# Moving the store and prefetch of the residual row tiles within the chunk loop, with a shorter drain

A Trainium2 kernel in Tile, reviewed for correctness before it was run.

## The reference

~~~python
import numpy as np
import jax
import jax.numpy as jnp
def _softmax(x, axis=-1):
    return jax.nn.softmax(x, axis=axis)
def _gelu(x):
    return jax.nn.gelu(x, approximate=True)
def _silu(x):
    return jax.nn.silu(x)
def _sigmoid(x):
    return jax.nn.sigmoid(x)
def _layernorm(x, axis=-1, eps=1e-05):
    m = jnp.mean(x, axis=axis, keepdims=True)
    v = jnp.var(x, axis=axis, keepdims=True)
    return (x - m) / jnp.sqrt(v + eps)
def _scatter_add(tgt, idx, src, axis=0):
    return tgt.at[idx].add(src)
def _segment_sum(src, seg, n):
    return jax.ops.segment_sum(src, seg, n)
kernel_name = 'mk_seq_preln_d1_jaxref_r4_762ed8'
def setup_inputs(seed: int=0):
    np.random.seed(seed)
    _w = jnp.asarray
    def _L0_attn_setup():
        import jax, jax.numpy as jnp
        import numpy as np
        D_MODEL = 256
        D_STATE = 64
        D_CONV = 4
        EXPAND = 2
        HEADDIM = 64
        NGROUPS = 1
        D_INNER = EXPAND * D_MODEL
        NHEADS = D_INNER // HEADDIM
        CONV_CH = D_INNER + 2 * NGROUPS * D_STATE
        D_PROJ = 2 * D_INNER + 2 * NGROUPS * D_STATE + NHEADS
        B_SZ, L_SEQ = (2, 256)
        def _silu(v):
            return v * jax.nn.sigmoid(v)
        def _mamba2(x, Win, convw, convb, dtb, Alog, Dsk, normw, Wout):
            b, l, _ = x.shape
            zxbcdt = x @ Win
            z, xBC, dt = jnp.split(zxbcdt, [D_INNER, D_INNER + CONV_CH], axis=-1)
            xBC = jax.lax.conv_general_dilated(xBC, convw, window_strides=(1,), padding=[(D_CONV - 1, 0)], dimension_numbers=('NLC', 'LIO', 'NLC'), feature_group_count=CONV_CH) + convb
            xBC = _silu(xBC)
            xs, Bm, Cm = jnp.split(xBC, [D_INNER, D_INNER + NGROUPS * D_STATE], axis=-1)
            xs = xs.reshape(b, l, NHEADS, HEADDIM)
            dt = jax.nn.softplus(dt + dtb)
            A = -jnp.exp(Alog)
            dA = jnp.exp(dt * A)
            def step(h, inp):
                dA_t, dt_t, B_t, C_t, x_t = inp
                dBx = jnp.einsum('bh,bn,bhp->bhpn', dt_t, B_t, x_t)
                h = dA_t[:, :, None, None] * h + dBx
                y = jnp.einsum('bn,bhpn->bhp', C_t, h)
                return (h, y)
            h0 = jnp.zeros((b, NHEADS, HEADDIM, D_STATE), x.dtype)
            inps = (jnp.transpose(dA, (1, 0, 2)), jnp.transpose(dt, (1, 0, 2)), jnp.transpose(Bm, (1, 0, 2)), jnp.transpose(Cm, (1, 0, 2)), jnp.transpose(xs, (1, 0, 2, 3)))
            _, ys = jax.lax.scan(step, h0, inps)
            y = jnp.transpose(ys, (1, 0, 2, 3)) + Dsk[None, None, :, None] * xs
            y = y.reshape(b, l, D_INNER)
            y = y * _silu(z)
            y = y * jax.lax.rsqrt(jnp.mean(y * y, axis=-1, keepdims=True) + 1e-05) * normw
            return y @ Wout
        key = jax.random.key(seed)
        ks = jax.random.split(key, 24)
        s = 0.02
        def direction(k0):
            kk = jax.random.split(k0, 8)
            return dict(Win=jax.random.normal(kk[0], (D_MODEL, D_PROJ), jnp.float32) * s, convw=jax.random.normal(kk[1], (D_CONV, 1, CONV_CH), jnp.float32) * 0.1, convb=jnp.zeros((CONV_CH,), jnp.float32), dtb=jnp.log(jnp.expm1(jax.random.uniform(kk[2], (NHEADS,), jnp.float32, 0.001, 0.1))), Alog=jnp.log(jax.random.uniform(kk[3], (NHEADS,), jnp.float32, 1.0, 16.0)), Dsk=jnp.ones((NHEADS,), jnp.float32), normw=jnp.ones((D_INNER,), jnp.float32), Wout=jax.random.normal(kk[4], (D_INNER, D_MODEL), jnp.float32) * s)
        f = direction(ks[0])
        bw = direction(ks[1])
        return {'x': jax.random.normal(ks[2], (B_SZ, L_SEQ, D_MODEL), jnp.float32), 'fWin': f['Win'], 'fconvw': f['convw'], 'fconvb': f['convb'], 'fdtb': f['dtb'], 'fAlog': f['Alog'], 'fD': f['Dsk'], 'fnormw': f['normw'], 'fWout': f['Wout'], 'bWin': bw['Win'], 'bconvw': bw['convw'], 'bconvb': bw['convb'], 'bdtb': bw['dtb'], 'bAlog': bw['Alog'], 'bD': bw['Dsk'], 'bnormw': bw['normw'], 'bWout': bw['Wout'], 'Wo': jax.random.normal(ks[3], (2 * D_MODEL, D_MODEL), jnp.float32) * s, 'bo': jnp.zeros((D_MODEL,), jnp.float32)}
    _L0_attn_in = _L0_attn_setup()
    def _L0_ffn_setup():
        import jax, jax.numpy as jnp
        import numpy as np
        key = jax.random.key(seed)
        k1, k2, k3, k4, k5 = jax.random.split(key, 5)
        d_in, d_out, r = (256, 256, 32)
        x = jax.random.normal(k1, (8, 2048, d_in), dtype=jnp.float32)
        W = jax.random.normal(k2, (d_out, d_in), dtype=jnp.float32) * (1.0 / np.sqrt(d_in))
        b = jax.random.normal(k3, (d_out,), dtype=jnp.float32) * 0.01
        V_r = jax.random.normal(k4, (d_in, r), dtype=jnp.float32) * (1.0 / np.sqrt(d_in))
        C = jax.random.normal(k5, (d_out, r), dtype=jnp.float32) * (1.0 / np.sqrt(r))
        return {'x': x, 'W': W, 'b': b, 'V_r': V_r, 'C': C}
    _L0_ffn_in = _L0_ffn_setup()
    _d = {'L0_attn_x': _L0_attn_in['x'], 'L0_attn_fWin': _L0_attn_in['fWin'], 'L0_attn_fconvw': _L0_attn_in['fconvw'], 'L0_attn_fconvb': _L0_attn_in['fconvb'], 'L0_attn_fdtb': _L0_attn_in['fdtb'], 'L0_attn_fAlog': _L0_attn_in['fAlog'], 'L0_attn_fD': _L0_attn_in['fD'], 'L0_attn_fnormw': _L0_attn_in['fnormw'], 'L0_attn_fWout': _L0_attn_in['fWout'], 'L0_attn_bWin': _L0_attn_in['bWin'], 'L0_attn_bconvw': _L0_attn_in['bconvw'], 'L0_attn_bconvb': _L0_attn_in['bconvb'], 'L0_attn_bdtb': _L0_attn_in['bdtb'], 'L0_attn_bAlog': _L0_attn_in['bAlog'], 'L0_attn_bD': _L0_attn_in['bD'], 'L0_attn_bnormw': _L0_attn_in['bnormw'], 'L0_attn_bWout': _L0_attn_in['bWout'], 'L0_attn_Wo': _L0_attn_in['Wo'], 'L0_attn_bo': _L0_attn_in['bo'], 'L0_ffn_W': _L0_ffn_in['W'], 'L0_ffn_b': _L0_ffn_in['b'], 'L0_ffn_V_r': _L0_ffn_in['V_r'], 'L0_ffn_C': _L0_ffn_in['C']}
    _x0 = _d['L0_attn_x']
    _d['L0_attn_x'] = jax.random.normal(jax.random.fold_in(jax.random.key(seed), 1), (8, 512, 256), dtype=_x0.dtype)
    del _x0
    return _d
def reference(L0_attn_x, L0_attn_fWin, L0_attn_fconvw, L0_attn_fconvb, L0_attn_fdtb, L0_attn_fAlog, L0_attn_fD, L0_attn_fnormw, L0_attn_fWout, L0_attn_bWin, L0_attn_bconvw, L0_attn_bconvb, L0_attn_bdtb, L0_attn_bAlog, L0_attn_bD, L0_attn_bnormw, L0_attn_bWout, L0_attn_Wo, L0_attn_bo, L0_ffn_W, L0_ffn_b, L0_ffn_V_r, L0_ffn_C):
    def _L0_attn_ref(x, fWin, fconvw, fconvb, fdtb, fAlog, fD, fnormw, fWout, bWin, bconvw, bconvb, bdtb, bAlog, bD, bnormw, bWout, Wo, bo):
        import jax, jax.numpy as jnp
        import numpy as np
        D_MODEL = 256
        D_STATE = 64
        D_CONV = 4
        EXPAND = 2
        HEADDIM = 64
        NGROUPS = 1
        D_INNER = EXPAND * D_MODEL
        NHEADS = D_INNER // HEADDIM
        CONV_CH = D_INNER + 2 * NGROUPS * D_STATE
        D_PROJ = 2 * D_INNER + 2 * NGROUPS * D_STATE + NHEADS
        B_SZ, L_SEQ = (2, 256)
        def _silu(v):
            return v * jax.nn.sigmoid(v)
        def _mamba2(x, Win, convw, convb, dtb, Alog, Dsk, normw, Wout):
            b, l, _ = x.shape
            zxbcdt = x @ Win
            z, xBC, dt = jnp.split(zxbcdt, [D_INNER, D_INNER + CONV_CH], axis=-1)
            xBC = jax.lax.conv_general_dilated(xBC, convw, window_strides=(1,), padding=[(D_CONV - 1, 0)], dimension_numbers=('NLC', 'LIO', 'NLC'), feature_group_count=CONV_CH) + convb
            xBC = _silu(xBC)
            xs, Bm, Cm = jnp.split(xBC, [D_INNER, D_INNER + NGROUPS * D_STATE], axis=-1)
            xs = xs.reshape(b, l, NHEADS, HEADDIM)
            dt = jax.nn.softplus(dt + dtb)
            A = -jnp.exp(Alog)
            dA = jnp.exp(dt * A)
            def step(h, inp):
                dA_t, dt_t, B_t, C_t, x_t = inp
                dBx = jnp.einsum('bh,bn,bhp->bhpn', dt_t, B_t, x_t)
                h = dA_t[:, :, None, None] * h + dBx
                y = jnp.einsum('bn,bhpn->bhp', C_t, h)
                return (h, y)
            h0 = jnp.zeros((b, NHEADS, HEADDIM, D_STATE), x.dtype)
            inps = (jnp.transpose(dA, (1, 0, 2)), jnp.transpose(dt, (1, 0, 2)), jnp.transpose(Bm, (1, 0, 2)), jnp.transpose(Cm, (1, 0, 2)), jnp.transpose(xs, (1, 0, 2, 3)))
            _, ys = jax.lax.scan(step, h0, inps)
            y = jnp.transpose(ys, (1, 0, 2, 3)) + Dsk[None, None, :, None] * xs
            y = y.reshape(b, l, D_INNER)
            y = y * _silu(z)
            y = y * jax.lax.rsqrt(jnp.mean(y * y, axis=-1, keepdims=True) + 1e-05) * normw
            return y @ Wout
        out_fwd = _mamba2(x, fWin, fconvw, fconvb, fdtb, fAlog, fD, fnormw, fWout)
        x_rev = jnp.flip(x, axis=1)
        out_rev = _mamba2(x_rev, bWin, bconvw, bconvb, bdtb, bAlog, bD, bnormw, bWout)
        out_rev = jnp.flip(out_rev, axis=1)
        out = jnp.concatenate([out_fwd, out_rev], axis=-1) @ Wo + bo
        return out
    def _L0_ffn_ref(x, W, b, V_r, C):
        import jax, jax.numpy as jnp
        import numpy as np
        base = jnp.einsum('bsd,od->bso', x, W) + b
        correction = jnp.einsum('bsr,or->bso', jnp.einsum('bsd,dr->bsr', x, V_r), C)
        return base + correction
    x = L0_attn_x
    x = x + _L0_attn_ref(_layernorm(x, axis=-1), L0_attn_fWin, L0_attn_fconvw, L0_attn_fconvb, L0_attn_fdtb, L0_attn_fAlog, L0_attn_fD, L0_attn_fnormw, L0_attn_fWout, L0_attn_bWin, L0_attn_bconvw, L0_attn_bconvb, L0_attn_bdtb, L0_attn_bAlog, L0_attn_bD, L0_attn_bnormw, L0_attn_bWout, L0_attn_Wo, L0_attn_bo)
    x = x + _L0_ffn_ref(_layernorm(x, axis=-1), L0_ffn_W, L0_ffn_b, L0_ffn_V_r, L0_ffn_C)
    return x
_drawn_inputs = setup_inputs
def setup_inputs(seed=0):
    import zlib
    import numpy as np
    out = dict(_drawn_inputs(seed))
    spreads = {'L0_attn_fconvb': (0.0, 0.1),
     'L0_attn_fD': (1.0, 0.2),
     'L0_attn_fnormw': (1.0, 0.2),
     'L0_attn_bconvb': (0.0, 0.1),
     'L0_attn_bD': (1.0, 0.2),
     'L0_attn_bnormw': (1.0, 0.2),
     'L0_attn_bo': (0.0, 0.1)}
    factors = {'L0_attn_fdtb': 8.0,
     'L0_attn_fAlog': 8.0,
     'L0_attn_bdtb': 8.0,
     'L0_attn_bAlog': 8.0,
     'L0_ffn_b': 8.0}
    for name, (base, spread) in spreads.items():
        noise = np.random.default_rng([zlib.crc32(name.encode()), seed]).standard_normal(out[name].shape)
        drawn = base * np.exp(spread * noise) if base else spread * noise
        out[name] = jnp.asarray(drawn.astype(out[name].dtype))
    for name, factor in factors.items():
        out[name] = (out[name] * factor).astype(out[name].dtype)
    return out
~~~

## The kernel before

This version deadlocked:

~~~text
DeadlockException: Deadlock detected!
Tile x1_7_3_6178 (needed by I-6179, InstDMACopy from kernel.py::484) is waiting for a slot of tag 'x1' of pool 'outp' (bufs=4); all of that tag's slots are held by x1_6_3_5871, x1_7_0_6176, x1_7_1_6025, x1_7_2_6027.
If the tiles on a line above must be live at the same time, raise bufs= for their tag or give some of them another tag.
  line 787, in kernel: with tile.TileContext(nc) as tc:
~~~

~~~python
from contextlib import ExitStack
import concourse.bass as bass
import concourse.tile as tile
from concourse import mybir
from concourse.masks import make_identity
from concourse._compat import with_exitstack
F32 = mybir.dt.float32
AF = mybir.ActivationFunctionType
ALU = mybir.AluOpType
PSUM = bass.MemoryType.PSUM
DRAM = bass.MemoryType.DRAM
P = 128
NB, L, DM = 8, 512, 256
NC = L // P
DI = 512
NS = 64
NH, HD = 8, 64
NK = DM // P
NBLK = DI // P
DPROJ = 2 * DI + 2 * NS + NH
XBC0, DT0 = DI, 2 * DI + 2 * NS
NSG = 2
R = 32
EPS = 1e-5
LOG1P_TERMS = 9
@with_exitstack
def tile_bimamba_ffn(
    ctx: ExitStack,
    tc: tile.TileContext,
    x: bass.AP,
    win: bass.AP,
    conv: bass.AP,
    heads: bass.AP,
    normw: bass.AP,
    wout_t: bass.AP,
    wo: bass.AP,
    bo: bass.AP,
    w_t: bass.AP,
    b_ffn: bass.AP,
    v_t: bass.AP,
    c_t: bass.AP,
    out: bass.AP,
):
    nc = tc.nc
    traced = nc.cur_bb.bb.instructions
    pinned = {"upto": len(traced)}
    def pin():
        for i in traced[pinned["upto"]:]:
            if i.engine in pinned:
                tc.add_manual_dep(
                    i, pinned[i.engine].name,
                    mybir.DependencyInfo(mybir.DependencyClass.NoSync, mybir.DependencyReason.DATA),
                    reason="order",
                )
            pinned[i.engine] = i
        pinned["upto"] = len(traced)
    pe, dve, act, pool, sp = nc.tensor, nc.vector, nc.scalar, nc.gpsimd, nc.sync
    const = ctx.enter_context(tc.tile_pool(name="const", bufs=1))
    dram = ctx.enter_context(tc.tile_pool(name="dram", bufs=2, space=DRAM))
    p_seed = ctx.enter_context(tc.tile_pool(name="p_seed", bufs=1, space=PSUM))
    p_proj = ctx.enter_context(tc.tile_pool(name="p_proj", bufs=3, space=PSUM))
    p_tr = ctx.enter_context(tc.tile_pool(name="p_tr", bufs=2, space=PSUM))
    p_y = ctx.enter_context(tc.tile_pool(name="p_y", bufs=2, space=PSUM))
    xin = ctx.enter_context(tc.tile_pool(name="xin", bufs=2))
    seqp = ctx.enter_context(tc.tile_pool(name="seq", bufs=2))
    small = ctx.enter_context(tc.tile_pool(name="small", bufs=2))
    convp = ctx.enter_context(tc.tile_pool(name="conv", bufs=2))
    chp = ctx.enter_context(tc.tile_pool(name="chunk", bufs=2))
    outp = ctx.enter_context(tc.tile_pool(name="outp", bufs=2))
    def ps(p, shape, name):
        return p.tile(shape, F32, name=name, tag=p.name)
    xt = {}
    def load(b, chunks=1):
        xt[b] = xin.tile([P, NC, DM], F32, name=f"x_{b}", tag="x")
        for c in range(0, NC, NC // chunks):
            cs = slice(c, c + NC // chunks)
            sp.dma_start(out=xt[b][:, cs], in_=x[b].rearrange("(c p) d -> p c d", p=P)[:, cs])
    win_sb = const.tile([P, 2, NK, DT0], F32, name="win_sb")
    wdt = const.tile([P, NK, 184], F32, name="wdt")
    conv_sb = const.tile([P, 2, NBLK + 1, 5], F32, name="conv_sb")
    normw_sb = const.tile([P, 2, NBLK], F32, name="normw_sb")
    bo_sb = const.tile([P, DM], F32, name="bo_sb")
    bf_sb = const.tile([P, DM], F32, name="bf_sb")
    dcol = const.tile([P, 2, NBLK], F32, name="dcol")
    dtb_col = const.tile([P, 1], F32, name="dtb_col")
    a_col = const.tile([P, 1], F32, name="a_col")
    def load_win(d, cols):
        sp.dma_start(out=win_sb[:, d, :, cols], in_=win[d].rearrange("(k p) n -> p k n", p=P)[:, :, cols])
    load(0, NC)
    for d in range(2):
        act.dma_start(out=conv_sb[:, d], in_=conv[d].rearrange("(k p) j -> p k j", p=P))
    load_win(0, slice(XBC0, DT0))
    load(1)
    load_win(1, slice(XBC0, DT0))
    pool.memset(wdt, 0.0)
    for d in range(2):
        act.dma_start(
            out=wdt[:, :, 56 + 64 * d:64 + 64 * d],
            in_=win[d].rearrange("(k p) n -> p k n", p=P)[:, :, DT0:DT0 + NH],
        )
        rows = slice(d * 64, (d + 1) * 64)
        for to, j in ((dtb_col, 0), (a_col, 1)):
            act.dma_start(
                out=to[rows, :], in_=heads[j, d].unsqueeze(0).unsqueeze(2).to_broadcast([NC * NSG, NH, 1])
            )
    for d in range(2):
        load_win(d, slice(0, XBC0))
    for d in range(2):
        sp.dma_start(out=normw_sb[:, d], in_=normw[d].rearrange("(k p) -> p k", p=P))
        for two in range(2):
            sp.dma_start(
                out=dcol[two * HD:(two + 1) * HD, d, :],
                in_=heads[2, d].rearrange("(k two) -> two k", two=2)[two:two + 1, :].to_broadcast([HD, NBLK]),
            )
    ident = const.tile([P, P], F32, name="ident")
    make_identity(nc, ident)
    seed = p_seed.tile([P, NC * P], F32, name="seed")
    ones = const.tile([P, 1], F32, name="ones")
    pool.memset(ones, 1.0)
    zeros = const.tile([P, P], F32, name="zeros")
    pool.memset(zeros, 0.0)
    neghalf = const.tile([P, NC], F32, name="neghalf")
    pool.memset(neghalf, -0.5)
    samed = const.tile([P, P], F32, name="samed")
    pool.memset(samed, 0.0)
    pool.memset(samed[:64, :64], 1.0)
    pool.memset(samed[64:, 64:], 1.0)
    fold = const.tile([P, 64], F32, name="fold")
    pool.tensor_tensor(fold, ident[:, :64], ident[:, 64:], ALU.add)
    cbd = []
    for i in range(2):
        cbd.append(const.tile([P, NC, 2, P], F32, name=f"cbd{i}"))
        pool.memset(cbd[i], 0.0)
    wy = const.tile([P, 2, NBLK, DM], F32, name="wy")
    wf = const.tile([P, NK, DM], F32, name="wf")
    staged = {}
    def load_weights():
        for d in range(2):
            wot = chp.tile([P, NK, DI], F32, name=f"wot{d}", tag="lam", bufs=6)
            sp.dma_start(out=wot, in_=wout_t[d].rearrange("(k p) n -> p k n", p=P))
            wo_sb = chp.tile([P, NK, DM], F32, name=f"wo_sb{d}", tag="yg", bufs=12)
            sp.dma_start(out=wo_sb, in_=wo[d * DM:(d + 1) * DM].rearrange("(k p) n -> p k n", p=P))
            staged[d] = wot, wo_sb
        wt_sb = chp.tile([P, NK, DM], F32, name="wt_sb", tag="yg", bufs=12)
        sp.dma_start(out=wt_sb, in_=w_t.rearrange("(k p) n -> p k n", p=P))
        vt_sb = outp.tile([R, DM], F32, name="vt_sb", tag="xh2")
        sp.dma_start(out=vt_sb, in_=v_t)
        ct_sb = outp.tile([R, DM], F32, name="ct_sb", tag="xh2")
        sp.dma_start(out=ct_sb, in_=c_t)
        staged["ffn"] = wt_sb, vt_sb, ct_sb
        sp.dma_start(out=bo_sb, in_=bo.to_broadcast([P, DM]))
        sp.dma_start(out=bf_sb, in_=b_ffn.to_broadcast([P, DM]))
    def prepare_wy(d):
        wot, wo_sb = staged[d]
        for blk in range(NBLK):
            pw = ps(p_y, [P, DM], f"pwy_{d}_{blk}")
            for k in range(NK):
                pe.matmul(
                    pw, lhsT=wot[:, k, blk * P:(blk + 1) * P], rhs=wo_sb[:, k, :],
                    start=(k == 0), stop=(k == NK - 1),
                )
            act.activation(wy[:, d, blk, :], pw, AF.Copy, scale=normw_sb[:, d, blk:blk + 1])
    def prepare_wf():
        wt_sb, vt_sb, ct_sb = staged["ffn"]
        for k in range(NK):
            pw = ps(p_y, [P, DM], f"pwf_{k}")
            pe.matmul(pw, lhsT=vt_sb[:, k * P:(k + 1) * P], rhs=ct_sb, start=True, stop=True)
            dve.tensor_tensor(wf[:, k, :], pw, wt_sb[:, k, :], ALU.add)
    def statistics(src, n, name, only=None, mv=None):
        if mv is None:
            mv = small.tile([P, n, 2], F32, name=f"{name}_mv", tag=f"mv{n}")
        for c in range(n) if only is None else only:
            st = small.tile([P, 6], F32, name=f"{name}_st{c}", tag="st", bufs=4)
            dve.bn_stats(st, src[:, c, :])
            dve.bn_aggr(mv[:, c, :], st)
        return mv
    def scales(mv, n, name):
        rs = small.tile([P, n], F32, name=f"{name}_rs", tag=f"lnrs{n}")
        nm = small.tile([P, n], F32, name=f"{name}_nm", tag=f"lnnm{n}")
        pool.tensor_scalar(rs, mv[:, :, 1], 1.0, EPS, ALU.mult, ALU.add)
        pool.tensor_tensor(rs, rs, neghalf[:, :n], ALU.pow)
        pool.tensor_tensor(nm, mv[:, :, 0], rs, ALU.mult)
        pool.tensor_scalar(nm, nm, -1.0, None, ALU.mult)
        return rs, nm
    seq = {b: {} for b in range(NB)}
    def stats1(b, c0):
        seq[b]["mv"] = statistics(xt[b], NC, f"ln1_{b}", range(c0, c0 + 2), seq[b].get("mv"))
    def scales1(b):
        seq[b]["rsnm"] = scales(seq[b].pop("mv"), NC, f"ln1_{b}")
    def norm1(b):
        rs, nm = seq[b].pop("rsnm")
        for c in range(NC):
            act.activation(
                xt[b][:, c, :], xt[b][:, c, :], AF.Identity, bias=nm[:, c:c + 1], scale=rs[:, c:c + 1]
            )
    def turn1(b, k):
        if k == 0:
            seq[b]["xhT"] = seqp.tile([P, NK, L], F32, name=f"xhT_{b}", tag="xhT", bufs=3)
        pt = ps(p_tr, [P, L], f"pxh_{b}_{k}")
        for c in range(NC):
            pe.transpose(pt[:, c * P:(c + 1) * P], xt[b][:, c, k * P:(k + 1) * P], ident)
        act.copy(seq[b]["xhT"][:, k, :], pt)
        if k == NK - 1:
            xt.pop(b)
    def sm(name, b0, shape=(P, P), bufs=1):
        return small.tile(list(shape), F32, name=f"{name}_{b0}", tag=name, bufs=bufs)
    F, W = slice(0, 64), slice(64, P)
    def steps_v(b0):
        pd = ps(p_tr, [P, P], f"pdt_{b0}")
        n = 0
        for i in range(NSG):
            for c in range(NC):
                w0 = 56 - (c * NSG + i) * NH
                for k in range(NK):
                    pe.matmul(
                        pd, lhsT=wdt[:, k, w0:w0 + P], rhs=seq[b0 + i]["xhT"][:, k, c * P:(c + 1) * P],
                        start=(n == 0), stop=(n == NSG * NC * NK - 1),
                    )
                    n += 1
        v = sm("v", b0)
        act.activation(v, pd, AF.Identity, bias=dtb_col[:, 0:1])
        return v
    class Steps:
        def __init__(self, b0, v):
            self.b0, self.v = b0, v
            self.r, self.dt, self.dec, self.wl = (sm(k, b0) for k in ("r", "dt", "dec", "wl"))
        def begin(m):
            pzu = ps(p_tr, [P, 2, P], f"pzu_{m.b0}")
            m.z, m.u = pzu[:, 0, :], pzu[:, 1, :]
            act.activation(m.u, m.v, AF.Abs)
            act.activation(m.u, m.u, AF.Exp, scale=-1.0)
        def ratio(m):
            dve.tensor_scalar(m.z, m.u, 2.0, None, ALU.add)
            dve.reciprocal(m.r, m.z)
            dve.tensor_tensor(m.z, m.u, m.r, ALU.mult)
            act.activation(m.u, m.z, AF.Square)
        def series(m):
            pol, u = m.r, m.u
            dve.tensor_scalar(pol, u, 1.0 / (2 * LOG1P_TERMS - 1), None, ALU.mult)
            for j in range(LOG1P_TERMS - 2, 0, -1):
                dve.scalar_tensor_tensor(pol, pol, 1.0 / (2 * j + 1), u, ALU.add, ALU.mult)
            dve.scalar_tensor_tensor(pol, pol, 1.0, m.z, ALU.add, ALU.mult)
            dve.tensor_scalar(u, m.v, 0.0, None, ALU.max)
            dve.scalar_tensor_tensor(m.dt, pol, 2.0, u, ALU.mult, ALU.add)
            dve.tensor_scalar(u, m.dt, a_col[:, 0:1], -1e30, ALU.mult, ALU.max)
            act.activation(u, u, AF.Exp)
            m.da = m.v
            act.copy(m.da, u)
        def decays(m):
            dec, wl, da, u = m.dec, m.wl, m.da, m.u
            dve.memset(wl[F, P - 1:P], 1.0)
            dve.memset(wl[W, 0:1], 1.0)
            dve.tensor_tensor_scan(wl[F, P - 2::-1], u[F, P - 1:0:-1], zeros[F, 1:], 1.0, ALU.mult, ALU.add)
            dve.tensor_tensor_scan(wl[W, 1:], u[W, :P - 1], zeros[W, 1:], 1.0, ALU.mult, ALU.add)
            dve.memset(da[F, 0:1], 0.0)
            dve.memset(da[W, P - 1:P], 0.0)
            dve.tensor_tensor_scan(dec[F], u[F], zeros[F], 1.0, ALU.mult, ALU.add)
            dve.tensor_tensor_scan(dec[W, ::-1], u[W, ::-1], zeros[W], 1.0, ALU.mult, ALU.add)
            g = {"rows": (m.dt, wl, dec)}
            g["dat"] = dram.tile([P, P], F32, name=f"dat_{m.b0}", tag="dat")
            g["dec"] = dram.tile([P, P], F32, name=f"dec_{m.b0}", tag="dec")
            sp.dma_start(out=g["dat"], in_=da)
            sp.dma_start(out=g["dec"], in_=dec)
            for i in range(NSG):
                seq[m.b0 + i]["g"], seq[m.b0 + i]["i"] = g, i
        def weigh(m):
            pool.tensor_tensor(m.wl, m.wl, m.dt, ALU.mult)
    def steps_by_token(b0):
        g = seq[b0]["g"]
        dt, wl, dec = g.pop("rows")
        pt = ps(p_tr, [P, 2, P], f"pdw_{b0}")
        pe.transpose(pt[:, 0, :], dt, ident)
        pe.transpose(pt[:, 1, :], wl, ident)
        g["dw"] = sm("dw", b0, (P, 2, P), bufs=2)
        act.copy(g["dw"], pt)
        last = sm("last", b0, (P, 64))
        act.activation(last[F], fold[F], AF.Copy, scale=dec[F, P - 1:P])
        act.activation(last[W], fold[W], AF.Copy, scale=dec[W, 0:1])
        pt = ps(p_tr, [P, NC, NSG * NH], f"ptot_{b0}")
        pe.matmul(pt.rearrange("p c j -> p (c j)"), lhsT=samed, rhs=last, start=True, stop=True)
        g["tot"] = sm("tot", b0, (P, NC, NSG * NH), bufs=2)
        act.copy(g["tot"][F], pt[F])
        act.copy(g["tot"][W], pt[W, ::-1, :])
    class Block:
        def __init__(self, b, d, blk):
            self.b, self.d, self.blk, self.s = b, d, blk, seq[b]
        def project(self):
            b, d, blk, s = self.b, self.d, self.blk, self.s
            if ("xc", d) not in s and blk < NBLK:
                s["xc", d] = seqp.tile([P, NBLK, L], F32, name=f"xc_{b}_{d}", tag="xc", bufs=4)
            c0 = XBC0 + blk * P
            pp = self.pp = ps(p_proj, [P, L], f"pp_{b}_{d}_{blk}")
            for k in range(NK):
                pe.matmul(
                    pp, lhsT=win_sb[:, d, k, c0:c0 + P], rhs=s["xhT"][:, k, :],
                    start=(k == 0), stop=(k == NK - 1),
                )
            if blk == NBLK:
                self.acc = convp.tile([P, L], F32, name=f"acc_{b}_{d}", tag="acc")
            else:
                self.acc = s["xc", d][:, blk, :]
            self.w = conv_sb[:, d, blk, :]
        def tap(self):
            act.activation(self.acc, self.pp, AF.Identity, bias=self.w[:, 4:5], scale=self.w[:, 3:4])
        def convolve(self):
            for j in range(1, 4):
                to, of = slice(j, L), slice(0, L - j)
                if self.d:
                    to, of = of, to
                dve.scalar_tensor_tensor(
                    self.acc[:, to], self.pp[:, of], self.w[:, 3 - j:4 - j], self.acc[:, to],
                    ALU.mult, ALU.add,
                )
        def silu(self):
            b, d, s = self.b, self.d, self.s
            if self.blk < NBLK:
                act.activation(self.acc, self.acc, AF.Silu)
                return
            if "bb" not in s:
                s["bb"] = seqp.tile([P, NC, P], F32, name=f"bb_{b}", tag="bb")
                s["cc"] = seqp.tile([P, NC, P], F32, name=f"cc_{b}", tag="cc")
            bs, cs = slice(0, NS), slice(NS, P)
            for to, rows in ((s["bb"], bs), (cbd[b % 2][:, :, d, :], cs), (s["cc"], cs)):
                half = to[d * NS:(d + 1) * NS]
                act.activation(
                    half if d == 0 else half[:, ::-1, :],
                    self.acc[rows, :].rearrange("p (c t) -> p c t", c=NC), AF.Silu,
                )
    def tokenwise_b(b):
        s = seq[b]
        pt = ps(p_tr, [P, NC, P], f"pbn_{b}")
        for c in range(NC - 1):
            pe.transpose(pt[:, c, :], s["bb"][:, c, :], ident)
        s["bn"] = seqp.tile([P, NC - 1, P], F32, name=f"bn_{b}", tag="bn")
        act.copy(s["bn"], pt[:, :NC - 1, :])
    def hb(ap):
        return ap.rearrange("p (h e) -> p h e", h=NH)
    class Pair:
        def __init__(self, b, c):
            self.b, self.c, self.s = b, c, seq[b]
            self.cn = (c, NC - 1 - c)
            self.tcol = [slice(n * P, (n + 1) * P) for n in self.cn]
            self.name = f"{b}_{c}"
            self.r0 = [d * 64 + (n * NSG + self.s["i"]) * NH for d, n in enumerate(self.cn)]
            self.xdt, self.xw = {}, {}
        def tile(self, tag, shape, bufs=2, d=""):
            return chp.tile(list(shape), F32, name=f"{tag}_{self.name}_{d}", tag=tag, bufs=bufs)
        def fetch(m):
            m.lam = [m.tile("lam", (P, NH, P), 6, d) for d in range(2)]
            for d in range(2):
                sp.dma_start(out=m.lam[d].rearrange("p h t -> p (h t)"), in_=m.spread("dat", d, P))
        def fetch_dec(m):
            if m.c:
                m.dec = m.tile("dec", (P, NH, P))
                for d in range(2):
                    sp.dma_start(
                        out=m.dec[d * NS:(d + 1) * NS].rearrange("p h t -> p (h t)"),
                        in_=m.spread("dec", d, NS),
                    )
        def spread(m, key, d, rows):
            of = m.s["g"][key][m.r0[d]:m.r0[d] + NH, :]
            return of.rearrange("h t -> (h t)").unsqueeze(0).to_broadcast([rows, NH * P])
        def scale_c(m):
            if m.c:
                pool.tensor_tensor(
                    m.dec, m.dec, m.s["cc"][:, m.c, :].unsqueeze(1).to_broadcast([P, NH, P]), ALU.mult
                )
        def scan(m, d):
            for a in range(2):
                lam = m.lam[d].rearrange("p (a h) t -> p a (h t)", a=2)[:, a, :]
                sd = seed
                if d:
                    lam, sd = lam[:, ::-1], seed[:, ::-1]
                dve.tensor_tensor_scan(lam, lam, sd, 0.0, ALU.mult, ALU.add)
        def turn(m, d):
            pt = ps(p_tr, [P, DI], f"pxs_{m.name}_{d}")
            for blk in range(NBLK):
                pe.transpose(pt[:, blk * P:(blk + 1) * P], m.s["xc", d][:, blk, m.tcol[d]], ident)
            m.xw[d] = m.tile("xs", (P, DI), 4, d)
            act.copy(m.xw[d], pt)
        def scale_x(m, d):
            dw = m.s["g"]["dw"]
            cols = slice(m.r0[d], m.r0[d] + NH)
            m.xdt[d] = m.tile("xdt", (P, DI), 4, d)
            for j, to in ((0, m.xdt[d]), (1, m.xw[d])):
                if j == 0 or m.c < NC - 1:
                    pool.tensor_tensor(
                        hb(to), hb(m.xw[d]), dw[:, j, cols].unsqueeze(2).to_broadcast([P, NH, HD]), ALU.mult
                    )
        def cb(m):
            m.pcb = ps(p_tr, [P, 2, P], f"cb_{m.name}")
            pe.matmul(
                m.pcb.rearrange("p d t -> p (d t)"), lhsT=m.s["bb"][:, m.c, :],
                rhs=cbd[m.b % 2][:, m.c].rearrange("p d t -> p (d t)"), start=True, stop=True,
            )
        def mix(m, d):
            dve.tensor_tensor(
                m.lam[d], m.lam[d], m.pcb[:, d, :].unsqueeze(1).to_broadcast([P, NH, P]), ALU.mult
            )
        def skip(m, d):
            yg = m.s["yg", d, m.cn[d]] = m.tile("yg", (P, NBLK, P), 12, d)
            for blk in range(NBLK):
                act.activation(
                    yg[:, blk, :], m.s["xc", d][:, blk, m.tcol[d]], AF.Copy, scale=dcol[:, d, blk:blk + 1]
                )
        def gate(m, d):
            if d == 0:
                m.sz = m.tile("sz", (P, 2, NBLK, P))
            pz = ps(p_proj, [P, NBLK, P], f"pz_{m.name}_{d}")
            for blk in range(NBLK):
                for k in range(NK):
                    pe.matmul(
                        pz[:, blk, :], lhsT=win_sb[:, d, k, blk * P:(blk + 1) * P],
                        rhs=m.s["xhT"][:, k, m.tcol[d]], start=(k == 0), stop=(k == NK - 1),
                    )
            m.pz = pz
        def gate_silu(m, d):
            act.activation(m.sz[:, d], m.pz, AF.Silu)
        def decay_state(m):
            if 0 < m.c < NC - 1:
                tot = m.s["g"]["tot"][:, m.c, m.s["i"] * NH:(m.s["i"] + 1) * NH]
                m.h_new = m.tile("h", (P, DI))
                pool.tensor_tensor(
                    hb(m.h_new), hb(m.s["h"]), tot.unsqueeze(2).to_broadcast([P, NH, HD]), ALU.mult
                )
        def outputs(m):
            m.py = [ps(p_y, [P, NBLK, P], f"py_{m.name}_{d}") for d in range(2)]
            def add(d, h, lhsT, rhs, first, last):
                blk, two = divmod(h, 2)
                pe.matmul(
                    m.py[d][two * HD:(two + 1) * HD, blk, :], lhsT=lhsT, rhs=rhs, start=first, stop=last,
                    skip_group_check=True,
                )
            order = [(d, 2 * blk + two) for blk in range(NBLK) for d in range(2) for two in range(2)]
            if m.c:
                for d, h in order:
                    rows = slice(d * NS, (d + 1) * NS)
                    add(d, h, m.s["h"][rows, h * HD:(h + 1) * HD], m.dec[rows, h, :], h < 2, False)
            for d in range(2):
                for h in range(NH):
                    add(d, h, m.xdt[d][:, h * HD:(h + 1) * HD], m.lam[d][:, h, :], m.c == 0 and h < 2, h >= NH - 2)
        def add_state(m):
            if m.c == NC - 1:
                return
            pst = ps(p_proj, [P, DI], f"pst_{m.name}")
            for d in range(2):
                rows = slice(d * NS, (d + 1) * NS)
                pe.matmul(pst[rows, :], lhsT=m.s["bn"][:, m.c, rows], rhs=m.xw[d], start=True, stop=True)
            if m.c == 0:
                m.h_new = m.tile("h", (P, DI))
                act.copy(m.h_new, pst)
            else:
                dve.tensor_tensor(m.h_new, m.h_new, pst, ALU.add)
            m.s["h"] = m.h_new
        def evict(m, d):
            yg = m.s["yg", d, m.cn[d]]
            dve.tensor_tensor(yg, m.py[d], yg, ALU.add)
        def times_gate(m, d):
            yg = m.s["yg", d, m.cn[d]]
            pool.tensor_tensor(yg, yg, m.sz[:, d], ALU.mult)
        def square(m, d):
            act.activation(m.sz[:, d], m.s["yg", d, m.cn[d]], AF.Square)
        def norm_sum(m):
            m.ss = ps(p_tr, [P, 2], f"ss_{m.name}")
            for d in range(2):
                pe.matmul(m.ss[:, d:d + 1], lhsT=m.sz[:, d, 0, :], rhs=ones, start=True, stop=True)
        def norm_mean(m):
            m.rs = small.tile([P, 2], F32, name=f"rms_{m.name}", tag="rms", bufs=8)
            dve.tensor_scalar(m.rs, m.ss, 1.0 / DI, EPS, ALU.mult, ALU.add)
        def norm_power(m):
            pool.tensor_tensor(m.rs, m.rs, neghalf[:, :2], ALU.pow)
            for d in range(2):
                m.s["rs", d, m.cn[d]] = m.rs[:, d:d + 1]
        def presum(m):
            sq = m.sz
            pool.tensor_tensor(sq[:, :, :2], sq[:, :, :2], sq[:, :, 2:], ALU.add)
            pool.tensor_tensor(sq[:, :, 0], sq[:, :, 0], sq[:, :, 1], ALU.add)
    class Tail:
        def __init__(self, b, c):
            self.b, self.c, self.s, self.name = b, c, seq[b], f"{b}_{c}"
            self.rows = slice(c * P, (c + 1) * P)
        def load(t):
            t.x1 = outp.tile([P, 1, DM], F32, name=f"x1_{t.name}", tag="x1", bufs=4)
            sp.dma_start(out=t.x1[:, 0, :], in_=x[t.b, t.rows, :])
        def bias1(t):
            pool.tensor_tensor(t.x1[:, 0, :], t.x1[:, 0, :], bo_sb, ALU.add)
        def project(t):
            t.pm = ps(p_proj if t.b == NB - 1 else p_y, [P, 2, DM], f"pm_{t.name}")
            for d in range(2):
                yg = t.s.pop(("yg", d, t.c))
                for blk in range(NBLK):
                    pe.matmul(
                        t.pm[:, d, :], lhsT=yg[:, blk, :], rhs=wy[:, d, blk, :],
                        start=(blk == 0), stop=(blk == NBLK - 1),
                    )
        def residual(t):
            for d in range(2):
                dve.scalar_tensor_tensor(
                    t.x1[:, 0, :], t.pm[:, d, :], t.s["rs", d, t.c], t.x1[:, 0, :], ALU.mult, ALU.add
                )
            t.mv = statistics(t.x1, 1, f"ln2_{t.name}")
        def scales(t):
            t.rs, t.nm = scales(t.mv, 1, f"ln2_{t.name}")
        def norm2(t):
            t.xh = outp.tile([P, DM], F32, name=f"xh2_{t.name}", tag="xh2")
            act.activation(t.xh, t.x1[:, 0, :], AF.Identity, bias=t.nm, scale=t.rs)
        def bias2(t):
            pool.tensor_tensor(t.x1[:, 0, :], t.x1[:, 0, :], bf_sb, ALU.add)
        def turn(t):
            pt = ps(p_tr, [P, NK, P], f"pxt_{t.name}")
            for k in range(NK):
                pe.transpose(pt[:, k, :], t.xh[:, k * P:(k + 1) * P], ident)
            t.xT = outp.tile([P, NK, P], F32, name=f"xT_{t.name}", tag="xT")
            act.copy(t.xT, pt)
        def ffn(t):
            t.pf = ps(p_y, [P, DM], f"pf_{t.name}")
            for k in range(NK):
                pe.matmul(t.pf, lhsT=t.xT[:, k, :], rhs=wf[:, k, :], start=(k == 0), stop=(k == NK - 1))
        def add_ffn(t):
            dve.tensor_tensor(t.x1[:, 0, :], t.pf, t.x1[:, 0, :], ALU.add)
        def store(t):
            sp.dma_start(out=out[t.b, t.rows, :], in_=t.x1[:, 0, :])
    blocks = [(d, blk) for blk in [NBLK, *range(NBLK)] for d in range(2)]
    first = {key: Block(0, *key) for key in blocks}
    xh = xt[0]
    halves = []
    for c0 in range(0, NC, 2):
        mv = statistics(xh[:, c0:c0 + 2], 2, f"ln1_0_{c0}")
        halves.append(scales(mv, 2, f"ln1_0_{c0}"))
    for half, (rs, nm) in enumerate(halves):
        c = 2 * half
        act.activation(xh[:, c, :], xh[:, c, :], AF.Identity, bias=nm[:, 0:1], scale=rs[:, 0:1])
        c += 1
        dve.tensor_scalar(xh[:, c, :], xh[:, c, :], rs[:, 1:2], nm[:, 1:2], ALU.mult, ALU.add)
    seq[0]["xhT"] = seqp.tile([P, NK, L], F32, name="xhT_0", tag="xhT", bufs=3)
    pt = [ps(p_tr, [P, L], f"pxh_0_{k}") for k in range(NK)]
    for c in range(NC):
        for k in range(NK):
            pe.transpose(pt[k][:, c * P:(c + 1) * P], xh[:, c, k * P:(k + 1) * P], ident)
    act.copy(seq[0]["xhT"][:, 0, :], pt[0])
    dve.tensor_copy(seq[0]["xhT"][:, 1, :], pt[1])
    xt.pop(0)
    for j in range(NC):
        dve.tensor_copy(seed[:, j * P:(j + 1) * P], ident)
    def projected(*key):
        first[key].project()
        first[key].tap()
    projected(0, NBLK)
    projected(0, 0)
    projected(0, 1)
    stats1(1, 0)
    first[0, NBLK].convolve()
    stats1(1, 2)
    scales1(1)
    norm1(1)
    for k in range(NK):
        turn1(1, k)
    first[0, NBLK].silu()
    v = steps_v(0)
    st = Steps(0, v)
    st.begin()
    act.activation(a_col, a_col, AF.Exp)
    first[0, 0].convolve()
    dve.tensor_scalar(a_col, a_col, -1.0, None, ALU.mult)
    st.ratio()
    first[0, 0].silu()
    projected(1, NBLK)
    first[0, 1].convolve()
    st.series()
    first[0, 1].silu()
    projected(1, 0)
    first[1, NBLK].convolve()
    st.decays()
    st.weigh()
    first[1, NBLK].silu()
    projected(1, 1)
    load_weights()
    first[1, 0].convolve()
    tokenwise_b(0)
    steps_by_token(0)
    first[1, 0].silu()
    projected(0, 2)
    first[1, 1].convolve()
    first[1, 1].silu()
    load(2)
    order = [(b, c) for b in range(NB) for c in range(NC)]
    n = len(order)
    pairs = {i: Pair(*order[i]) for i in range(2)}
    for i in range(2):
        pairs[i].fetch()
        pairs[i].fetch_dec()
    q = pairs[0]
    projected(1, 2)
    first[0, 2].convolve()
    first[0, 2].silu()
    projected(0, 3)
    first[1, 2].convolve()
    first[1, 2].silu()
    projected(1, 3)
    q.scan(0)
    first[0, 3].convolve()
    first[0, 3].silu()
    q.turn(0)
    q.scale_x(0)
    first[1, 3].convolve()
    q.skip(0)
    first[1, 3].silu()
    q.gate(0)
    q.gate_silu(0)
    q.turn(1)
    q.scale_x(1)
    q.gate(1)
    q.gate_silu(1)
    q.cb()
    q.skip(1)
    q.mix(0)
    q.scan(1)
    q.mix(1)
    prepare_wy(0)
    prepare_wy(1)
    prepare_wf()
    pin()
    todo = {}
    for b in range(1, NB):
        if b == 1:
            share = ((0, 0, 4), (0, 1, 3), (0, 2, 3))
        elif b % NSG:
            share = ((b - 2, 3, 3), (b - 1, 0, 3), (b - 1, 1, 2), (b - 1, 2, 2))
        else:
            share = ((b - 2, 3, 3), (b - 1, 0, 1), (b - 1, 1, 3), (b - 1, 2, 3))
        k = 0
        for bb, c, m in share:
            todo[bb, c] = [Block(b, *blocks[k + j]) for j in range(m)]
            k += m
    ends = [(b, c) for b in range(NB) for c in (1, 2, 0, 3)]
    begin = [min(j + NC - 1, n - 1 + (j % NC) // 2) if j >= n - NC else j + NC - 1 for j in range(n)]
    tails = {}
    def when(t, *what):
        for one in t if isinstance(t, list) else [t]:
            if one is not None:
                for w in what:
                    getattr(one, w)()
    def begun(at):
        return [tails[j] for j in range(n) if begin[j] == at]
    st = late = before = None
    for i in range(n + 3):
        p, q = pairs.get(i), pairs.get(i + 1)
        b, c = order[i] if i < n else (NB, 0)
        t, t0 = begun(i), begun(i - 1)
        work = todo.get((b, c), [])
        work = work + [None] * (4 - len(work))
        even = b % NSG == 0
        ahead = b + 2 if even else b + 1
        if i + 2 < n:
            pairs[i + 2] = Pair(*order[i + 2])
            pairs[i + 2].fetch()
        when(begun(i - 2), "store")
        for j in range(n):
            if begin[j] == i + 1:
                tails[j] = Tail(*ends[j])
                tails[j].load()
        if even and c == 0 and b + 3 < NB:
            load(b + 3)
        if not even and c == 1 and b + 3 < NB:
            load(b + 3)
        when(t0, "scales", "norm2", "bias2")
        when(before, "norm_power")
        if p:
            p.decay_state()
        when(late, "silu")
        if p:
            p.outputs()
            for d in range(2):
                p.evict(d)
                p.times_gate(d)
            p.add_state()
        if q:
            for d in range(2):
                q.turn(d)
        when(work[0], "project")
        if p:
            for d in range(2):
                p.square(d)
        when(work[0], "tap")
        when(t0, "turn")
        if q:
            q.cb()
            q.gate(0)
            q.gate_silu(0)
            for d in range(2):
                q.scale_x(d)
        if st and c == 0:
            st.begin()
            st.ratio()
        if q:
            for d in range(2):
                q.scan(d)
            q.skip(0)
        when(work[0], "convolve", "silu")
        if q:
            q.mix(0)
            q.mix(1)
        if st and c == 0:
            st.series()
            st.decays()
            st.weigh()
        when(t0, "ffn", "add_ffn")
        when(t, "bias1")
        if p:
            p.presum()
        if q:
            q.scale_c()
        when(t, "project", "residual")
        if even and 1 <= c <= 2 and ahead + 1 < NB:
            stats1(ahead + 1, 2 * c - 2)
        if even and c == 0 and ahead < NB:
            stats1(ahead, 2)
            if b == 0:
                stats1(ahead, 0)
            scales1(ahead)
        if not even and c == 3 and b + 3 < NB:
            stats1(b + 3, 0)
        if even and c == 2 and ahead + 1 < NB:
            scales1(ahead + 1)
        when(work[1], "project", "tap")
        if q:
            q.skip(1)
        when(work[1], "convolve")
        if q:
            q.gate(1)
            q.gate_silu(1)
        when(work[1], "silu")
        if p:
            p.norm_sum()
            p.norm_mean()
        if c == 0 and b + 1 < NB:
            tokenwise_b(b + 1)
        for w in work[2:]:
            when(w, "project", "tap", "convolve")
        if b == 0:
            when(work[3], "silu")
        late, before = work[2], p
        if i + 2 < n:
            pairs[i + 2].fetch_dec()
        if even and c in (1, 3) and ahead < NB:
            one = ahead + (c == 3)
            norm1(one)
            turn1(one, 0)
            turn1(one, 1)
            if c == 3:
                st = Steps(ahead, steps_v(ahead))
        if not even and c == 1 and st:
            steps_by_token(ahead)
            st = None
        pairs.pop(i, None)
        pin()
def kernel(**inputs):
    import numpy as np
    import concourse.bacc as bacc
    from concourse.bass_utils import run_bass_kernel_spmd
    g = {k: np.asarray(v) for k, v in inputs.items()}
    def both(name):
        return [g[f"L0_attn_f{name}"], g[f"L0_attn_b{name}"]]
    arrays = {
        "x": g["L0_attn_x"],
        "win": np.stack(both("Win")),
        "conv": np.stack(
            [np.concatenate([w[:, 0, :].T, b[:, None]], axis=1) for w, b in zip(both("convw"), both("convb"))]
        ),
        "heads": np.stack([np.stack(both(n)) for n in ("dtb", "Alog", "D")]),
        "normw": np.stack(both("normw")),
        "wout_t": np.stack([w.T for w in both("Wout")]),
        "wo": g["L0_attn_Wo"],
        "bo": g["L0_attn_bo"][None, :],
        "w_t": g["L0_ffn_W"].T,
        "b_ffn": g["L0_ffn_b"][None, :],
        "v_t": g["L0_ffn_V_r"].T,
        "c_t": g["L0_ffn_C"].T,
    }
    arrays = {f"in_{k}_dram": np.ascontiguousarray(v) for k, v in arrays.items()}
    nc = bacc.Bacc("TRN2", target_bir_lowering=False, num_devices=1)
    args = [
        nc.dram_tensor(k, v.shape, mybir.dt.from_np(v.dtype), kind="ExternalInput").ap()
        for k, v in arrays.items()
    ]
    args.append(nc.dram_tensor("out_0_dram", (NB, L, DM), F32, kind="ExternalOutput").ap())
    with tile.TileContext(nc) as tc:
        tile_bimamba_ffn(tc, *args)
    r = run_bass_kernel_spmd(nc, [arrays], core_ids=[0])
    return r.results[0]["out_0_dram"]
~~~

## The change

The change reorders the SP queue so that the `x1` tag of pool `outp` needs at most its four slots, even in the last trips, where two tails start together. Each tail is now stored at the end of the trip that runs its FFN, and the next tails' rows are loaded right after that. Storing one trip earlier lets the loop end after `n + 2` trips instead of `n + 3`. The arithmetic of the kernel is meant to stay the same.

~~~diff
--- before.py
+++ after.py
@@ -642,9 +642,9 @@
                     getattr(one, w)()
     def begun(at):
         return [tails[j] for j in range(n) if begin[j] == at]
     st = late = before = None
-    for i in range(n + 3):
+    for i in range(n + 2):
         p, q = pairs.get(i), pairs.get(i + 1)
         b, c = order[i] if i < n else (NB, 0)
         t, t0 = begun(i), begun(i - 1)
         work = todo.get((b, c), [])
@@ -653,13 +653,8 @@
         ahead = b + 2 if even else b + 1
         if i + 2 < n:
             pairs[i + 2] = Pair(*order[i + 2])
             pairs[i + 2].fetch()
-        when(begun(i - 2), "store")
-        for j in range(n):
-            if begin[j] == i + 1:
-                tails[j] = Tail(*ends[j])
-                tails[j].load()
         if even and c == 0 and b + 3 < NB:
             load(b + 3)
         if not even and c == 1 and b + 3 < NB:
             load(b + 3)
@@ -741,8 +736,13 @@
             when(work[3], "silu")
         late, before = work[2], p
         if i + 2 < n:
             pairs[i + 2].fetch_dec()
+        when(t0, "store")
+        for j in range(n):
+            if begin[j] == i + 1:
+                tails[j] = Tail(*ends[j])
+                tails[j].load()
         if even and c in (1, 3) and ahead < NB:
             one = ahead + (c == 3)
             norm1(one)
             turn1(one, 0)
~~~

## The check

The check is the build for the chip, then a run in the instruction-level simulator with its race detector on. The run must end, and the outputs must be finite and agree with the reference within bounds. The ways it can end:

A. it passes
B. a data race: two accesses to the same memory (SBUF, PSUM or DRAM) that nothing orders, a PSUM bank conflict among them
C. a semaphore race: a wait that different increments can meet, or an increment or clear that is not ordered with a wait and can change what the wait sees
D. deadlock or hang: instructions wait on each other for ever, whether the build finds the cycle, the simulator stops, or the run times out
E. NaN or inf turns up in an output or on the way
F. wrong values: finite, but they differ from the reference by more than the check allows
G. a read of memory that was never written or still holds another tile's data, or an access out of bounds
H. the build refuses the kernel: no space, an operand or instruction that the hardware rules do not allow, or a check of the builder such as low-precision accumulation
I. the chip stops the program with an error

## The review, before the run

**Slots of `x1` (the tag that deadlocked).** Here n = 32. `begin[j]` is j + 3 up to j = 27, which gives 30. The `min` gives 31, 31, 32, 32 for j = 28 to 31, the tails (7,1), (7,2), (7,0) and (7,3).

`pin()` holds each engine to trace order. A slot can therefore only come from a tile whose last access is traced before the new tile's first write.
- Old order, trip 31: the loads of (7,0) and (7,3) preceded the store of (6,3). Five tiles were live on four slots, which matches the message.
- New order, trip 30: `when(t0, "store")` stores `begun(29)`. Tail (6,3) stays live and two tiles are loaded, so three are live.
- New order, trip 31: (6,3) is in `t0` and is stored first. (7,1) and (7,2) stay live and two tiles are loaded, so exactly four are live. (7,0) takes the free slot. (7,3) waits for the store of (6,3), which is earlier on SP.
- Trips 32 and 33 only store.

**No cycle through SP.** The store waits for `add_ffn` on DVE in the same trip. That needs `ffn`, `turn` and `norm2` of the same trip, and none of them needs a later SP instruction. The `fetch` for pair i+3 now queues behind the store. It is first needed by `q.scan` in trip i+2, so the delay costs time only.

**Trip counts.** The last `begin` is 32, so its `t0` trip is 33, the last of `range(n + 2)`. Every j appears once in `begun(i)` and once in `begun(i - 1)`, so all 32 row blocks are stored. The smallest `begin` is 3 and its load falls in trip 2. `t = begun(i)` is evaluated at the top of the trip, after the previous trip's end filled `tails`, so no KeyError arises.

**Order on one `x1` tile.** The order is load, `bias1`, two `residual` updates, statistics, `norm2` read, `bias2`, `add_ffn`, store. Each step is traced after the one it needs, and Tile tracks the tile. The next load into that slot waits for the store's completion. Output rows are disjoint.

**Paired tails at the end.**
- `mv1`: two live, and the old pair is consumed by `scales` at the top of the trip. Two slots suffice.
- `lnrs1` and `lnnm1`: two slots, used one tail after the other.
- `xh2` and `xT`: two each, and both earlier tiles are released by then.
- `pm` for b = 7 uses `p_proj` (3 banks), with each project followed by its residual. `pf` uses `p_y` after `evict`.
- `yg` peaks at 9 of 12.

The old deadlock report named no other waiting tag, although the other engines could run into trip 32.

**Data ready for the early tails.** (7,1) and (7,2) need pairs 29 and 30, and `norm_power` for pair 30 runs at the top of trip 31. (7,0) and (7,3) need pairs 28 and 31, and `before` carries pair 31 into trip 32. `yg` is final after `times_gate`.

**Tail trips.** At i ≥ 32, b = 8 and c = 0. Every guarded branch fails (`ahead < NB`, `b + 1 < NB`), `st` is None since (5,1), and `late` and `p` are None or handled.

**Unchanged parts checked.**
- PSUM uses 1 + 3 + 2 + 2 = 8 banks.
- In `outputs` the first matmul per bank and 64-partition half has start set. Later column groups overwrite where the bits are clear, which agrees with the Trainium skill's PSUM page.
- No DVE instruction takes two PSUM tensors.
- `xhT` (3), `xc` (4), `bb`, `cc`, `bn` and `x` (2) hold with their reuse distances. `cbd[b % 2]` is rewritten at (b,3), after the last `cb` in (b,2).
- The log1p series has 9 terms. `a_col` times dt is clamped at -1e30 and its exponential goes to zero, not to inf.

**Least trust.** The four-of-four count in trip 31 has no spare slot. It holds because the store is traced ahead of both loads. A smaller risk is that the preceding version never ran, so its values rest on reading.

Chances: A 93%, B 1%, C 0.5%, D 2%, E 0.5%, F 1.5%, G 0.5%, H 0.5%, I 0.5%.

Forecast: A

## The result

The version passed the check.

## Why

**The tag that stuck before.** The list `begin` gives j + 3 up to j = 27. The `min` then gives 31, 31, 32, 32 for the tails (7,1), (7,2), (7,0), (7,3). Two tails therefore start together twice at the end, and (6,3), with begin 30, comes just ahead of them.

In the version before, both the store and the loads stood near the top of a trip.
- Trip 30 loads (7,1) and (7,2).
- Trip 31 stores `begun(29)`, which is (6,0), then loads (7,0), then loads (7,3).
- The store of (6,3) comes in trip 32, through `when(begun(i - 2), "store")`.

So the load of (7,3) stands first on SP and the store of (6,3) after it, and `pin()` keeps SP in that order. The load waits for a slot that (6,3) holds, and the store that would free it cannot pass the load. The other three holders are stored later still. The deadlock report names this waiter and these four holders.

**What orders it now.** Both actions stand at the end of the trip, in this order:

`when(t0, "store")`
`tails[j].load()`

After trip 30 the live tiles are (6,3), (7,1) and (7,2). In trip 31 `t0` is (6,3). It is stored first, and then (7,0) and (7,3) are loaded, so four live tiles meet `bufs=4`. The store waits for `add_ffn` of the same trip, whose inputs need no later SP instruction, so SP cannot close a cycle there.

**Every row block is stored.** The largest `begin` is 32, and its `t0` trip is 33, the last trip of `range(n + 2)`. The smallest is 3, loaded at the end of trip 2, before `begun(i)` looks it up in trip 3.

**Data order on one tile.** Load, `bias1`, `residual`, `norm2`, `bias2`, `add_ffn` and store are traced in that order, and Tile makes each wait for the one it needs. The move changes the distance between these steps, not their order.

**Slips that would have broken it (not run).**
- With the store moved to the end but the loads left at the top, trip 31 would again ask for five tiles before (6,3) is stored, and the deadlock would return.
- With both moved but the store still taking `begun(i - 2)`, trip 31 would free (6,0) and keep (6,3). That also makes five.
- Even with slots to spare, that same store with `range(n + 2)` would never store the last tails. They would need trip 34, and the rows of (7,0) and (7,3) would stay unwritten.

**What the evidence does not settle.** The pass shows that the build found no deadlock, the run ended and the values agreed. It does not show which slot each tile took, nor the time gained or lost. Whether `bufs=5` with the old order would also pass was not run. The version before never got past the build, so this pass is the only run shown for the kernel's values.

## On a chip

No run on a chip is shown. The Trainium skill's page on ScalarE activation LUTs describes the `Exp` and `Silu` tables as fits with an error budget, off by up to 165 ULP for `exp` as measured on inputs in [1,2). The simulated pass gives no chip timing for the moved loads and stores, and nothing shown measures that.

## The review in hindsight

The review was right. The deciding step was the live count of `x1` in trips 30 and 31, with `begin` worked out as numbers and the store's place compared with the two loads on SP. The same count reproduced the earlier deadlock report, which made it credible for the new order. The trip count then closed the other changed line, `range(n + 2)`.

Two supports were thinner than the rest. The sentence "The old deadlock report named no other waiting tag, although the other engines could run into trip 32" draws comfort from a different instruction order, and how far the engines got is not shown in the report. The line that `xhT`, `xc`, `bb` and the others "hold with their reuse distances" gives no distances. Neither carried the forecast: the change moves none of those tags' own instructions, though it does change where the `dat` fetches stand on SP against the store. The review's rule that a slot can "only come from a tile whose last access is traced before the new tile's first write" is also broader than `pin()` gives, since `pin()` orders each engine by itself. It holds for `x1` because the store and the loads are both on SP.

## What to carry to other kernels

When a schedule clamps its last entries with a `min`, count live tiles in those last trips and not only in the steady state: here two tails start together there, and the count reaches five in one order and four in the other. Where a release and the acquire that needs its slot are on the same queue, and that queue is held to trace order, the release must be traced first, so read the two lines in code order with their trip numbers. When a release moves by one trip, recompute the loop bound, so that the last item still reaches its store.
